# Final expert combine: gathers into idle weight and staging memory with adds on GpSimd and VectorE, plus reordered VectorE table work

A Trainium2 kernel in raw Bass, reviewed for correctness before it was run.

## The reference

~~~python
import numpy as np
import jax
import jax.numpy as jnp
def _softmax(x, axis=-1):
    return jax.nn.softmax(x, axis=axis)
def _gelu(x):
    return jax.nn.gelu(x, approximate=True)
def _silu(x):
    return jax.nn.silu(x)
def _sigmoid(x):
    return jax.nn.sigmoid(x)
def _layernorm(x, axis=-1, eps=1e-05):
    m = jnp.mean(x, axis=axis, keepdims=True)
    v = jnp.var(x, axis=axis, keepdims=True)
    return (x - m) / jnp.sqrt(v + eps)
def _scatter_add(tgt, idx, src, axis=0):
    return tgt.at[idx].add(src)
def _segment_sum(src, seg, n):
    return jax.ops.segment_sum(src, seg, n)
kernel_name = 'mk_pixart_resid_d1_seqx_r4_b0005e'
def setup_inputs(seed: int=0):
    np.random.seed(seed)
    _w = jnp.asarray
    def _rec_inputs():
        import jax
        import jax.numpy as jnp
        _rk = jax.random.key(seed)
        x = -0.0002928 + 1 * jax.random.normal(jax.random.fold_in(_rk, 1), (16, 128, 512), jnp.float32)
        _lenS = 128 - jax.random.randint(jax.random.fold_in(_rk, 7), (16,), 0, max(1, 128 // 4) + 1, jnp.int32)
        _lenS2 = 128 - jax.random.randint(jax.random.fold_in(_rk, 8), (16,), 0, max(1, 128 // 4) + 1, jnp.int32)
        _ctx_2048P = jax.random.normal(jax.random.fold_in(_rk, 11), (16, 16, 512), jnp.float32)
        _ctx_2048c = jax.random.dirichlet(jax.random.fold_in(_rk, 511), 0.3 * jnp.ones((16,), jnp.float32), (16, 128))
        _ctx_2048t = jnp.einsum('bsk,bkd->bsd', _ctx_2048c, _ctx_2048P)
        _ctx_2048t = _ctx_2048t * jax.lax.rsqrt(jnp.mean(jnp.square(_ctx_2048t)) + 1e-12) * 0.953939
        ctx_2048 = -1.39393e-06 + 0.999914 * (_ctx_2048t + 0.3 * jax.random.normal(jax.random.fold_in(_rk, 611), (16, 128, 512), jnp.float32))
        itok_B_779_1933 = jax.random.randint(jax.random.fold_in(_rk, 12), (16,), 779, 1934, jnp.int32)
        return (x, ctx_2048, itok_B_779_1933)
    x, ctx_2048, itok_B_779_1933 = _rec_inputs()
    def _L0_xcond_setup():
        import jax, jax.numpy as jnp
        import numpy as np
        NUM_HEADS = 8
        HEAD_DIM = 64
        AVG_K_LENGTH = 20
        SCALE = 1.0 / (HEAD_DIM ** 0.5 * float(np.log(AVG_K_LENGTH)))
        key = jax.random.key(seed)
        k1, k2, k3, k4 = jax.random.split(key, 4)
        B, HD, LQ, LK = (4, NUM_HEADS * HEAD_DIM, 512, 512)
        q = jax.random.normal(k1, (B, HD, LQ), dtype=jnp.float32)
        k = jax.random.normal(k2, (B, HD, LK), dtype=jnp.float32)
        v = jax.random.normal(k3, (B, HD, LK), dtype=jnp.float32)
        k_length = jax.random.randint(k4, (B,), 128, LK + 1, dtype=jnp.int32)
        return {'q': q, 'k': k, 'v': v, 'k_length': k_length}
    _L0_xcond_all = _L0_xcond_setup()
    _L0_xcond_in = {k: v for k, v in _L0_xcond_all.items() if k in ()}
    del _L0_xcond_all
    def _L0_ffn_setup():
        import jax, jax.numpy as jnp
        import numpy as np
        NUM_ACT = 2
        key = jax.random.key(seed)
        k1, k2, k3, k4, k5 = jax.random.split(key, 5)
        B, S, D, I, E = (4, 128, 512, 1024, 8)
        x = jax.random.normal(k1, (B, S, D), dtype=jnp.float32)
        gate_w = jax.random.normal(k2, (E, D), dtype=jnp.float32) * 0.02
        w1 = jax.random.normal(k3, (E, I, D), dtype=jnp.float32) * 0.02
        w2 = jax.random.normal(k4, (E, D, I), dtype=jnp.float32) * 0.02
        w3 = jax.random.normal(k5, (E, I, D), dtype=jnp.float32) * 0.02
        return {'x': x, 'gate_w': gate_w, 'w1': w1, 'w2': w2, 'w3': w3}
    _L0_ffn_all = _L0_ffn_setup()
    _L0_ffn_in = {k: v for k, v in _L0_ffn_all.items() if k in ('gate_w', 'w1', 'w2', 'w3')}
    del _L0_ffn_all
    return {'x': x, 'ctx_2048': ctx_2048, 'itok_B_779_1933': itok_B_779_1933, 'L0_ffn_gate_w': _L0_ffn_in['gate_w'], 'L0_ffn_w1': _L0_ffn_in['w1'], 'L0_ffn_w2': _L0_ffn_in['w2'], 'L0_ffn_w3': _L0_ffn_in['w3']}
def reference(x, ctx_2048, itok_B_779_1933, L0_ffn_gate_w, L0_ffn_w1, L0_ffn_w2, L0_ffn_w3):
    import jax
    import jax.numpy as jnp
    def _L0_xcond_ref(q, k, v, k_length):
        import jax, jax.numpy as jnp
        import numpy as np
        NUM_HEADS = 8
        HEAD_DIM = 64
        AVG_K_LENGTH = 20
        SCALE = 1.0 / (HEAD_DIM ** 0.5 * float(np.log(AVG_K_LENGTH)))
        b, hd, lq = q.shape
        lk = k.shape[-1]
        d = hd // NUM_HEADS
        qh = q.reshape(b, NUM_HEADS, d, lq)
        kh = k.reshape(b, NUM_HEADS, d, lk)
        vh = v.reshape(b, NUM_HEADS, d, lk)
        s = SCALE * jnp.log(k_length.astype(jnp.float32))[:, None, None, None]
        attn = jnp.einsum('bhdq,bhdk->bhqk', qh, kh)
        attn = jax.nn.softmax(s * attn, axis=-1)
        out = jnp.einsum('bhqk,bhdk->bhdq', attn, vh)
        return out.reshape(b, hd, lq)
    def _L0_ffn_ref(x, gate_w, w1, w2, w3):
        import jax, jax.numpy as jnp
        import numpy as np
        NUM_ACT = 2
        B, S, D = x.shape
        xt = x.reshape(-1, D)
        scores = jnp.einsum('ti,ei->te', xt, gate_w)
        probs = jax.nn.softmax(scores, axis=-1)
        expert_weights, expert_indices = jax.lax.top_k(probs, NUM_ACT)
        expert_weights = expert_weights / expert_weights.sum(axis=-1, keepdims=True)
        x1 = jax.nn.silu(jnp.einsum('ti,eoi->teo', xt, w1))
        x3 = jnp.einsum('ti,eoi->teo', xt, w3)
        expert_outs_all = jnp.einsum('teo,eio->tei', x1 * x3, w2)
        sel = jnp.take_along_axis(expert_outs_all, expert_indices[:, :, None], axis=1)
        out = jnp.einsum('tai,ta->ti', sel, expert_weights)
        return out.reshape(B, S, D)
    x = x + _L0_xcond_ref(_layernorm(x, axis=-1), ctx_2048, ctx_2048, itok_B_779_1933)
    x = x + _L0_ffn_ref(_layernorm(x, axis=-1), L0_ffn_gate_w, L0_ffn_w1, L0_ffn_w2, L0_ffn_w3)
    return x
_drawn_inputs = setup_inputs
def setup_inputs(seed=0):
    import zlib
    import numpy as np
    out = dict(_drawn_inputs(seed))
    spreads = {}
    factors = {}
    for name, (base, spread) in spreads.items():
        noise = np.random.default_rng([zlib.crc32(name.encode()), seed]).standard_normal(out[name].shape)
        drawn = base * np.exp(spread * noise) if base else spread * noise
        out[name] = jnp.asarray(drawn.astype(out[name].dtype))
    for name, factor in factors.items():
        out[name] = (out[name] * factor).astype(out[name].dtype)
    return out
~~~

## The kernel before

This version passed the check below.

Parts that the change does not touch are left out, as marked.

~~~python
from contextlib import ExitStack
import numpy as np
import concourse.bass as bass
from concourse import mybir
ALU = mybir.AluOpType
ACT = mybir.ActivationFunctionType
F32 = mybir.dt.float32
BF16 = mybir.dt.bfloat16
I32 = mybir.dt.int32
U32 = mybir.dt.uint32
AX_X = mybir.AxisListType.X
P = 128
LOOP_FIRST, LOOP_LAST = 2, 6
LEAD = 4
ENGINE_STEPS = {"prep": 10, "keys": 4, "z": 4, "route_a": 6, "route_b": 5}
class Batch:
    def __init__(self, pair, parity, low, high):
        self.pair, self.parity = pair, parity
        self.low, self.high = low, high
    @property
    def n(self):
        return self.pair * 2 + self.parity
# ... lines 23 to 29 left out
class Steps:
    def __init__(self, wait, sem, index, each):
        self.wait, self.sem, self.index, self.each, self.done = wait, sem, index, each, 0
    def step(self, instruction):
        self.done += 1
        instruction.then_inc(self.sem, 1)
        self.wait(self.sem, self.index * self.each + self.done)
    def end(self):
        assert self.done == self.each, (self.done, self.each)
def build(nc, x, ctx_kv, lengths, wpack, gate_t, out):
    B, HD, L = x.shape
    LK = ctx_kv.shape[2]
    H = 8
    DH = HD // H
    E, _, WLEN = wpack.shape
    D = L
    I = WLEN // (3 * D // P)
    KD, KI = D // P, I // P
    assert WLEN == KD * I * 2 + KI * D and HD == P and L == LK == 512
    SCALE = 1.0 / (64 ** 0.5 * float(np.log(20)))
    EPS = 1e-5
    TOK = B * P
    REG = TOK + P
    T = (2 * TOK + E * (P - 1)) // P
    SURE = 2 * TOK // P
    CH = 1024
    NCH = WLEN // CH
    CH2 = 2 * CH
    NCH2 = WLEN // CH2
    KROWS, MROW = 6 * DH, 6 * DH
    ROW = D + 2
    pd = nc.dram_tensor("parts_dram", [B, 2, P, 6, L], BF16, kind="Internal").ap()
    zs = nc.dram_tensor("slots_dram", [E * REG, ROW], F32, kind="Internal").ap()
    ys = nc.dram_tensor("expert_out_dram", [T * P, D], F32, kind="Internal").ap()
    sums_dram = nc.dram_tensor("sums_dram", [B, H, L], F32, kind="Internal").ap()
    recips_dram = nc.dram_tensor("recips_dram", [B, H, L], F32, kind="Internal").ap()
    maxima_dram = nc.dram_tensor("maxima_dram", [B, 2, H * L], BF16, kind="Internal").ap()
    with ExitStack() as cx:
        def sb(name, shape, dt):
            return cx.enter_context(nc.sbuf_tensor(name, shape, dt))
        def pb(name, shape, dt=F32):
            return cx.enter_context(nc.psum_tensor(name, shape, dt))
        def sem(name):
            return cx.enter_context(nc.semaphore(name))
        xres = sb("xres", [P, B, L], F32)
        W = sb("W", [P, 2 * 2 * WLEN], BF16)
        stage = sb("stage", [P, 2, CH], F32)
        ident = sb("ident", [P, P], F32)
        numbers = sb("numbers", [P, E], F32)
        first_rows = sb("first_rows", [P, E], F32)
        margin = sb("margin", [P, 2], F32)
        experts2 = sb("experts2", [P, B, 2], F32)
        rows = sb("rows", [P, B, 2], F32)
        half = 2 * WLEN
        probs = W[:, half:half + 16384].bitcast(F32).rearrange("p (b j k q) -> p b j k q", b=2, j=4, k=2)
        ks = W[:, half + 16384:half + 24576].rearrange("p (b h k) -> p b h k", b=2, h=H)
        U = sb("U", [P, 11264], F32)
        qs = U[:, 0:4096].bitcast(BF16).rearrange("p (b h q) -> p b h q", b=2, h=H)
# ... lines 88 to 134 left out
        gates = sb("gates", [P, T], F32)
        total = sb("total", [P, 1], F32)
        fidx = sb("fidx", [P, B, 2], I32)
        small = U[:, 8192:9216]
        t3 = U[:, 7168:7168 + T * (E - 1)].rearrange("p (t e) -> p t e", e=E - 1)
        c3 = U[:, 7680:7680 + 2 * B * E].rearrange("p (n e) -> p n e", e=E)
        k3 = U[:, 7936:7936 + E * B].rearrange("p (e k) -> p e k", k=B)
        tiles, cum, tbase, base, delta, zero_rows = (small[:, n * E:(n + 1) * E] for n in range(6))
        row_t = small[:, 192:192 + T]
        at_base = small[:, 256:256 + 2 * B]
        until = norm[:, 0:B * B].rearrange("p (b k) -> p b k", k=B)
        cum_b, need_b, odd_b, parts_b = (rest[:, n * B:(n + 1) * B] for n in range(4))
        odd_i = rest[:, 4 * B:5 * B].bitcast(I32)
        hb = U[:, 0:1024].bitcast(BF16).rearrange("p (n s i) -> p n s i", n=2, s=2)
        rows_in = stage[:, :, :].rearrange("p a c -> p (a c)")
        xrow = rows_in[:, 0:2 * ROW].rearrange("p (b d) -> p b d", b=2)
        xb = rows_in[:, 1032:1544].bitcast(BF16).rearrange("p (s d) -> p s d", s=2)
        xT = U[:, 1024:2048].bitcast(BF16).rearrange("p (b s k t) -> p b s k t", b=2, s=2, k=KD)
        act_g = U[:, 2048:3072]
        hbuf = U[:, 3072:4096]
        hT = U[:, 4096:6144].bitcast(BF16).rearrange("p (b n s k t) -> p b n s k t", b=2, n=2, s=2, k=KI // 2)
        yb = U[:, 6144:7168].rearrange("p (b d) -> p b d", b=2)
        stage2 = U[:, 7168:11264].rearrange("p (b c) -> p b c", b=2)
        sc = [pb(f"scores{i}", [P, 512]) for i in range(2)]
        p1 = [pb(f"rows{i}", [P, 1024]) for i in range(2)]
        ob = pb("heads_out", [P, 512])
        misc = pb("misc", [P, 512])
        up = [[p1[0][:, 0:512], p1[1][:, 0:512]], [p1[0][:, 512:1024], p1[1][:, 512:1024]]]
        names = """setup numbered consts rows_set gate_in len_in ln_ready sb_ready table_chain
            prep_steps keys_steps first_keys first_scale first_steps z_steps route_a_steps route_b_steps queries_out keys_out
            sums_out rec_out m_out den_in rec_in m_in cv_in p1_ready p1_used scores_ready exp_done pv_done
            og_ready vt_ps vt_ready u_ready us_ready t_ready x1_ready x1_kept zt_ps zt_ready
            gate_ready gate_used mask_ready rank_ready rank_used idx_ready rec_ready st1_steps
            st2_steps st1_ready st2_ready prep_done z_ready mt_ready m_steps m_ready chunk_steps
            chunk2_steps w_ready tab_ready zero_out tiles_done x_hi x_lo up_ready silu_done h_ready
            h_hi h_lo yb_ready pool_held dve_held sp_held act_held out_done last_ready last_counted needs_ready row_gate margin_ready row_steps gate_steps row_read rows_zero zero_act
            attn_done cnt_ready zero_ready tables_done cv_zero table_prep""".split()
        S = {n: sem(n) for n in names}
        loads = [sem(f"loads{i}") for i in range(2)]
        st_in = [[sem(f"stack{i}{j}") for j in range(2)] for i in range(2)]
        slots_out = [sem(f"slots_out{i}") for i in range(2)]
        w_in = [sem(f"w_in{i}") for i in range(2)]
        w2_in = [sem(f"w2_in{i}") for i in range(2)]
        xrow_in = [sem(f"xrow_in{i}") for i in range(2)]
        xt_in = [sem(f"xt_in{i}") for i in range(2)]
        ht_in = [sem(f"ht_in{i}") for i in range(2)]
        y_out = [sem(f"y_out{i}") for i in range(2)]
        first_in = [sem(f"first_in{i}") for i in range(4)]
        second_in = [sem(f"second_in{i}") for i in range(4)]
        def slots(engine, body):
            for b in range(-3, 2 * LOOP_FIRST):
                body(Batch(b // 2, b % 2, b, b))
            with engine.Fori(LOOP_FIRST, LOOP_LAST) as i:
                for par in range(2):
                    body(Batch(i, par, 2 * LOOP_FIRST + par, 2 * LOOP_LAST - 2 + par))
            for b in range(2 * LOOP_LAST, B + 2):
                body(Batch(b // 2, b % 2, b, b))
        N_CONST = 9
        block = cx.enter_context(nc.Block())
        @block.sync
        def _(sp):
            sp.dma_start(len_i[:, :], lengths.partition_broadcast(P)).then_inc(S["len_in"], 16)
            sp.dma_start(gw[:, :, :], gate_t.rearrange("(k p) e -> p k e", p=P)).then_inc(S["gate_in"], 16)
            def reload(b, half_h):
                heads = slice(4 * half_h, 4 * half_h + 4)
                for n, stacked in enumerate((qs, ks)):
                    sp.dma_start(stacked[0:KROWS, b.parity, heads, :],
                                 pd[bass.ds(b.n, 1), n, 4 * DH * half_h:4 * DH * (half_h + 1)].rearrange(
                                     "o (h d) c q -> (o d c) h q", h=4)).then_inc(st_in[b.parity][half_h], 16)
            def store_parts(b, n):
                dst = pd[bass.ds(b.n, 1), n].rearrange("o p c q -> (o p) c q")
                src = parts[:, b.parity]
                for first, count, part in ((0, 3, 0), (3, 2, 1), (5, 1, 2)):
                    values = src[:, 0:count, :] if n == 0 else \
                        src[:, 3 + part:4 + part, :].to_broadcast([P, count, L])
                    sp.dma_start(dst[:, first:first + count, :], values).then_inc(S[("queries_out", "keys_out")[n]], 16)
            def slot(b):
# ... lines 212 to 237 left out
                if ahead2:
                    sp.wait_ge(S["prep_done"], b.n + 3)
                    sp.nop().then_inc(S["sp_held"], 1)
                    store_parts(pbt, 0)
                    sp.wait_ge(S["keys_out"], b.n * 48 + 144)
                    sp.nop().then_inc(S["sp_held"], 1)
                    sp.wait_ge(S["queries_out"], b.n * 48 + 144)
                    sp.nop().then_inc(S["sp_held"], 1)
                    if b.within(0, B - 1):
                        sp.wait_ge(S["scores_ready"], b.n * 32 + 16)
# ... lines 248 to 252 left out
                if behind:
                    sp.wait_ge(S["rec_out"], b.n * 16)
                    sp.nop().then_inc(S["sp_held"], 1)
                    if b.within(2, B):
                        sp.wait_ge(S["t_ready"], b.n - 1)
                        sp.nop().then_inc(S["sp_held"], 1)
                    sp.dma_start(rb[:, :], recips_dram[bass.ds(pv.n, 1)].rearrange("o h q -> (o h) q")
                                 .unsqueeze(1).to_broadcast([H, DH, L])).then_inc(S["rec_in"], 16)
# ... lines 261 to 276 left out
            def load_row(t, par, later=True):
                if later:
                    sp.wait_ge(S["row_read"], t - 1)
                    sp.nop().then_inc(S["sp_held"], 1)
                r = sp.value_load(tab[0:1, 0, bass.ds(t, 1)], min_val=0, max_val=E * REG - P)
                sp.dma_start(xrow[:, par, :], zs[bass.ds(r, P), :]).then_inc(xrow_in[par], 16)
            def turn_x(t, par, first=False):
                sp.wait_ge(S["x_lo"], t + 1)
                if not first:
                    sp.wait_ge(S["up_ready"], t * 2 - 2)
                sp.nop().then_inc(S["sp_held"], 1)
                sp.dma_start_transpose(xT[:, par].rearrange("p s k t -> p (s k) t"),
                                       xb[:, :, :].rearrange("p s d -> p (s d)")).then_inc(xt_in[par], 16)
            def turn_h(t, par, first=False):
                for n in range(2):
                    sp.wait_ge(S["h_lo"], t * 2 + n + 1)
                    if not first and n == 0:
                        sp.nop().then_inc(S["sp_held"], 1)
                        sp.wait_ge(S["tiles_done"], t)
                    sp.nop().then_inc(S["sp_held"], 1)
                    sp.dma_start_transpose(hT[:, par, n].rearrange("p s k t -> p (s k) t"),
                                           hb[:, n].rearrange("p s i -> p (s i)")).then_inc(ht_in[n], 16)
            def store_tile(t, par):
                sp.wait_ge(S["yb_ready"], t + 1)
                sp.dma_start(ys[bass.ds(t * P, P), :], yb[:, par, :]).then_inc(y_out[par], 16)
            def step(t, par, first=False, x=True, row=True):
                turn_h(t, par, first)
# ... lines 304 to 310 left out
            turn_x(0, 0, first=True)
            sp.wait_ge(S["zero_out"], 16 * (1 + T - SURE + E // 2))
            sp.wait_ge(S["zero_act"], 16 * (E // 2))
            sp.wait_ge(S["tab_ready"], 1)
            load_row(1, 1, later=False)
            load_row(2, 0)
            turn_x(1, 1, first=True)
            load_row(3, 1)
            step(0, 0, first=True)
            with sp.Fori(0, (T - 5) // 2) as i:
                step(i * 2 + 1, 1)
                step(i * 2 + 2, 0)
            step(T - 4, 1, row=False)
            step(T - 3, 0, row=False)
            step(T - 2, 1, x=False, row=False)
            step(T - 1, 0, x=False, row=False)
            store_tile(T - 1, 0)
            for b in range(B):
                sp.wait_ge(second_in[b % 4], b // 4 * 16 + 16)
                sp.dma_start(out[b:b + 1].rearrange("o p d -> p o d"), xres[:, b:b + 1, :]) \
                    .then_inc(S["out_done"], 16)
            sp.wait_ge(S["out_done"], 16 * B)
        @block.gpsimd
        def _(pool):
            g = nc.gpsimd
            def hold(semaphore, value):
                pool.wait_ge(semaphore, value)
                g.nop().then_inc(S["pool_held"], 1)
            c = S["consts"]
            g.memset(mhalf[:, :], -0.5).then_inc(c, 1)
            g.memset(zero[:, :], 0.0).then_inc(c, 1)
            hold(c, 2)
            def constants():
                k = S["setup"]
                g.iota(tio_i[:, :], pattern=[[1, T + 1]], base=0, channel_multiplier=0).then_inc(S["numbered"], 1)
                g.memset(ident[:, :], 0.0).then_inc(k, 1)
                g.memset(selu[:, :, :], 0.0).then_inc(k, 1)
# ... lines 348 to 361 left out
                hold(c, N_CONST)
            def high_low(steps, dst_hi, dst_lo, src, tmp=None, moving=False):
                if moving:
                    steps.step(g.tensor_tensor(dst_hi, src, zero[:, :].to_broadcast(src.shape), ALU.add))
# ... lines 366 to 374 left out
            def slot(b):
# ... lines 376 to 403 left out
                if b.within(1, 1):
                    for n in range(2):
                        pool.dma_start(stage[:, n, :], wpack[0, :, n * CH:(n + 1) * CH]).then_inc(w_in[n], 16)
                if b.within(2, 1 + NCH):
                    n = b.n - 2
# ... lines 409 to 427 left out
                if pv2.within(0, B - 1):
                    hold(S["idx_ready"], b.n - 1)
                    g.tensor_copy(z[:, b.parity, D + 1:D + 2],
                                  experts2[:, bass.ds(pv2.n, 1), 0:1].rearrange("p o a -> p (o a)")) \
                        .then_inc(S["row_steps"], 1)
                    hold(S["row_steps"], b.n - 1)
                    hold(S["row_gate"], b.n - 1)
                    for a in range(2):
                        pool.indirect_dma_start(
                            out=zs[:, :], out_offset=bass.IndirectOffsetOnAxis(ap=idx[:, b.parity, a:a + 1], axis=0),
                            in_=z[:, b.parity, :], in_offset=None).then_inc(slots_out[b.parity], 16)
                if b.within(0, 0):
                    g.memset(z[:, 0, :], 0.0).then_inc(S["rows_zero"], 1)
                    hold(S["rows_zero"], 1)
                    pool.dma_start(zs[0:P, :], z[:, 0, :]).then_inc(S["zero_out"], 16)
                    for t in range(SURE, T):
                        pool.dma_start(ys[t * P:(t + 1) * P, :], z[:, 0, 0:D]).then_inc(S["zero_out"], 16)
                pv = b.plus(-1)
                if pv.within(0, B - 1):
                    hold(S["us_ready"], b.n)
                    hold(S["rec_in"], b.n * 16)
                    g.tensor_tensor(us[:, :], us[:, :], rb[:, :], ALU.mult).then_inc(S["t_ready"], 1)
                    hold(S["t_ready"], b.n)
                    xr = xres[:, bass.ds(pv.n, 1), :].rearrange("p o q -> p (o q)")
# ... lines 452 to 466 left out
            def expert(e, e_par):
# ... lines 468 to 472 left out
                for ch in range(NCH2):
                    steps = Steps(hold, S["chunk2_steps"], (e - 1) * NCH2 + ch, 2)
                    hold(w2_in[ch % 2], (e - 1) * (8 * NCH2) + (16 * (ch // 2) + 16))
                    col = e_par * half + ch * CH2
                    high_low(steps, W[:, col:col + CH2], W[:, col + WLEN:col + WLEN + CH2], stage2[:, ch % 2, :])
                    steps.end()
                    if ch + 2 < NCH2:
                        load(ch + 2)
                g.nop().then_inc(S["w_ready"], 1)
            hold(S["cv_zero"], 1)
            hold(S["zero_ready"], 1)
            for e in range(0, E, 2):
                r = pool.value_load(etab[0:1, 0, e:e + 1], min_val=0, max_val=E * REG - P)
                pool.dma_start(zs[bass.ds(r, P), :], cv[:, :]).then_inc(S["zero_out"], 16)
            hold(S["attn_done"], 1)
            hold(S["tables_done"], 1)
            for par in range(2):
                hold(xt_in[par], 16)
            expert(1, 1)
            with pool.Fori(1, E // 2) as i:
                for par in range(2):
                    e = i * 2 + par
                    last = pool.value_load(etab[0:1, 1, bass.ds(e - 2, 1)], min_val=1, max_val=T + 1)
                    hold(S["tiles_done"], last)
                    expert(e, par)
            hold(S["needs_ready"], 1)
            hold(S["x1_kept"], B)
            def add(b, a, landed):
                pool.indirect_dma_start(
                    out=xres[:, b, :], out_offset=None, in_=ys[:, :],
                    in_offset=bass.IndirectOffsetOnAxis(ap=fidx[:, b, a:a + 1], axis=0), compute_op=ALU.add) \
                    .then_inc(landed[b % 4], 16)
            def add_second(b):
                hold(first_in[b % 4], b // 4 * 16 + 16)
                add(b, 1, second_in)
            for b in range(B):
                for par in range(2):
                    stored = pool.value_load(btab[0:1, par, b:b + 1], min_val=16, max_val=16 * ((T + 1) // 2))
                    hold(y_out[par], stored)
                if b >= 4:
                    hold(second_in[b % 4], b // 4 * 16)
                add(b, 0, first_in)
                if b >= 2:
                    add_second(b - 2)
            add_second(B - 2)
            add_second(B - 1)
        @block.scalar
        def _(act):
            s = nc.scalar
            act.wait_ge(S["len_in"], 16)
            s.activation(len_f[:, :], len_i[:, :], ACT.Copy).then_inc(S["ln_ready"], 1)
            act.wait_ge(S["ln_ready"], 1)
            s.activation(sb_col[:, :], len_f[:, :], ACT.Ln).then_inc(S["ln_ready"], 1)
            def slot(b):
                nb, pv, pv2 = b.plus(1), b.plus(-1), b.plus(-2)
                full, behind = b.within(0, B - 1), pv.within(0, B - 1)
                if b.within(-2, -2):
                    act.wait_ge(S["consts"], 2)
                    for rows_ in (W[96:128, half + 16384:half + 24576], U[96:128, 0:4096].bitcast(BF16)):
                        s.activation(rows_, zero[96:128, 0:1].to_broadcast([32, 8192]), ACT.Copy) \
                            .then_inc(S["rows_set"], 1)
                    act.wait_ge(S["rows_set"], 3)
                    s.activation(ks[MROW:MROW + 2], ks[MROW:MROW + 2], ACT.Copy, bias=1.0).then_inc(S["rows_set"], 1)
                def exps(w, us_):
                    if not full:
                        return
                    for u in us_:
                        j, kk = u // 2, u % 2
# ... lines 541 to 567 left out
                if pv.within(0, B - 1):
                    act.wait_ge(S["u_ready"], b.n)
                    if pv.within(1, B - 1):
                        act.wait_ge(S["z_ready"], b.n - 1)
                        s.nop().then_inc(S["act_held"], 1)
                        act.wait_ge(S["x1_kept"], b.n - 1)
                    s.activation(us[:, :], misc[:, :], ACT.Copy).then_inc(S["us_ready"], 1)
                exps(1, range(4, 8))
                if pv2.within(0, B - 1):
                    act.wait_ge(S["margin_ready"], b.n - 1)
                    s.activation(z[:, b.parity, D:D + 1], margin[:, b.parity:b.parity + 1], ACT.Exp) \
                        .then_inc(S["row_gate"], 1)
                exps(2, range(6))
                if full:
# ... lines 582 to 585 left out
                if pv.within(0, B - 1):
                    act.wait_ge(S["x1_ready"], b.n)
                    s.activation(xres[:, bass.ds(pv.n, 1), :].rearrange("p o q -> p (o q)"), us[:, :], ACT.Copy) \
                        .then_inc(S["x1_kept"], 1)
            slots(act, slot)
            s.activation(len_f[:, 0:1], zero[:, :], ACT.Silu).then_inc(S["table_prep"], 1)
            act.wait_ge(S["cv_zero"], 1)
            act.wait_ge(S["zero_ready"], 1)
            for e in range(1, E, 2):
                r = act.value_load(etab[0:1, 0, e:e + 1], min_val=0, max_val=E * REG - P)
                act.dma_start(zs[bass.ds(r, P), :], cv[:, :]).then_inc(S["zero_act"], 16)
            def x_high(t, par, first=False):
                act.wait_ge(xrow_in[par], (t - par) * 8 + 16)
# ... lines 599 to 618 left out
        def _(dve):
            v = nc.vector
            dve.wait_ge(S["ln_ready"], 2)
            v.tensor_scalar(sb_col[:, :], sb_col[:, :], SCALE, None, ALU.mult).then_inc(S["sb_ready"], 1)
            def number():
                dve.wait_ge(S["consts"], N_CONST)
# ... lines 625 to 635 left out
            def slot(b):
# ... lines 637 to 651 left out
                if routes:
                    a_steps = Steps(dve.wait_ge, S["route_a_steps"], pv2.n, ENGINE_STEPS["route_a"])
                    dve.wait_ge(S["gate_ready"], b.n - 1)
                    two = experts2[:, bass.ds(pv2.n, 1), :].rearrange("p o a -> p (o a)")
                    v.nop().then_inc(S["dve_held"], 1)
                    a_steps.step(v.max(sorted8[:, :], misc[:, 0:E]))
                    v.nop().then_inc(S["dve_held"], 1)
                    a_steps.step(v.max_index(order8[:, :], sorted8[:, :], misc[:, 0:E]))
                    v.nop().then_inc(S["gate_used"], 1)
                maxima(range(2, 3))
                if routes:
                    a_steps.step(v.tensor_tensor(margin[:, b.parity:b.parity + 1], sorted8[:, 1:2], sorted8[:, 0:1],
                                                 ALU.subtract))
                    v.nop().then_inc(S["margin_ready"], 1)
                    a_steps.step(v.tensor_copy(two, order8[:, 0:2]))
                    a_steps.step(v.tensor_tensor(masks[:, :, :], numbers[:, :].unsqueeze(1).to_broadcast([P, 2, E]),
# ... lines 668 to 673 left out
                if lb.within(0, B - 1):
# ... lines 675 to 681 left out
                    dve.wait_ge(S["st1_steps"], b.n + 4)
                    v.nop().then_inc(S["dve_held"], 1)
                    v.bn_aggr(mv1[:, lb.parity, :], st1[:, :]).then_inc(S["st1_ready"], 1)
                maxima(range(6, 7))
# ... lines 686 to 700 left out
                if routes:
                    row = rows[:, bass.ds(pv2.n, 1), :].rearrange("p o a -> p (o a)")
                    b_steps.step(v.tensor_reduce(row, place[:, 0:2, :], AX_X, ALU.add))
                    if b.within(4, B + 1):
                        dve.wait_ge(slots_out[pv2.parity], pv2.pair * 32)
                    v.nop().then_inc(S["dve_held"], 1)
                    b_steps.step(v.tensor_copy(idx[:, b.parity, :], row))
                    b_steps.end()
# ... lines 709 to 745 left out
                if pv.within(0, B - 1):
# ... lines 747 to 752 left out
                    if pv.within(1, B - 1):
                        dve.wait_ge(S["z_ready"], b.n - 1)
                    v.nop().then_inc(S["dve_held"], 1)
                    v.bn_aggr(mv2[:, :], st2[:, :]).then_inc(S["st2_ready"], 1)
                maxima(range(14, 15))
# ... lines 758 to 761 left out
            def take_y(t, par, early=False):
                dve.wait_ge(S["tiles_done"], t + 2)
                if not early:
                    dve.wait_ge(y_out[par], (t - par) * 8)
                v.tensor_scalar(yb[:, par, :], ob[:, :], gates[:, bass.ds(t, 1)], None, ALU.mult).then_inc(S["yb_ready"], 1)
            def x_low(t, par):
                dve.wait_ge(S["x_hi"], t + 1)
                v.tensor_tensor(xb[:, 1, :], xrow[:, par, 0:D], xb[:, 0, :], ALU.subtract).then_inc(S["x_lo"], 1)
            def row_gates(t, par):
                other, first = xrow[:, par, D:D + 1], xrow[:, par, D + 1:D + 2]
                own = gates[:, bass.ds(t, 1)]
                v.tensor_scalar(own, first, expt[:, bass.ds(t, 1)], other, ALU.is_equal, ALU.max) \
                    .then_inc(S["gate_steps"], 1)
                v.tensor_scalar(total[:, :], other, 1.0, None, ALU.add).then_inc(S["row_read"], 1)
                dve.wait_ge(S["row_read"], t + 1)
                v.nop().then_inc(S["dve_held"], 1)
                v.reciprocal(total[:, :], total[:, :]).then_inc(S["gate_steps"], 1)
                dve.wait_ge(S["gate_steps"], t * 3 + 2)
                v.nop().then_inc(S["dve_held"], 1)
                v.tensor_tensor(own, own, total[:, :], ALU.mult).then_inc(S["gate_steps"], 1)
                dve.wait_ge(S["gate_steps"], t * 3 + 3)
                v.nop().then_inc(S["dve_held"], 1)
            st = Steps(dve.wait_ge, S["table_chain"], 1, 7)
            link = st.step
            dve.wait_ge(S["pv_done"], 4 * B)
            chosen = experts2[:, :, :].rearrange("p b a -> p (b a)").unsqueeze(2)
            link(v.tensor_tensor(c3, numbers[:, :].unsqueeze(1).to_broadcast([P, 2 * B, E]),
                                 chosen.to_broadcast([P, 2 * B, E]), ALU.is_equal))
            link(v.tensor_tensor(last_b[:, :], c3[:, 0:2 * B:2, E - 1], c3[:, 1:2 * B:2, E - 1], ALU.add))
            v.nop().then_inc(S["last_ready"], 1)
            dve.wait_ge(S["cnt_ready"], 1)
            cnt = misc[:, 0:E]
            link(v.tensor_tensor(zero_rows, cnt, first_rows[:, :], ALU.add))
            link(v.tensor_copy(etab[:, 0, 1:E], zero_rows[:, 1:E]))
            link(v.tensor_scalar(etab[:, 0, 0:1], zero_rows[:, 0:1], float(P), None, ALU.max))
            v.nop().then_inc(S["zero_ready"], 1)
            link(v.tensor_tensor(k3, cnt.unsqueeze(2).to_broadcast([P, E, B]),
                                 tile_at[:, :].unsqueeze(1).to_broadcast([P, E, B]), ALU.is_gt))
            link(v.tensor_reduce(tiles, k3, AX_X, ALU.add))
            link(v.tensor_tensor(upto[:, :, :], upto[:, :, :], tiles.unsqueeze(1).to_broadcast([P, E, E]), ALU.mult))
            link(v.tensor_reduce(cum, upto[:, :, :], AX_X, ALU.add))
            link(v.tensor_scalar(etab[:, 1, :], cum, 1.0, None, ALU.add))
            link(v.tensor_tensor(t3, tio[:, 0, 0:T].unsqueeze(2).to_broadcast([P, T, E - 1]),
                                 cum[:, 0:E - 1].unsqueeze(1).to_broadcast([P, T, E - 1]), ALU.is_ge))
# ... lines 806 to 825 left out
            def tile(t, par, first=False, early=False, x=True):
                for n in range(2):
                    half_h = hbuf[:, n * 512:(n + 1) * 512]
                    dve.wait_ge(S["silu_done"], t * 2 + n + 1)
                    if not first:
                        dve.wait_ge(S["h_lo"], t * 2 + n - 1)
                    v.tensor_tensor(half_h, up[n][1], act_g[:, n * 512:(n + 1) * 512], ALU.mult) \
                        .then_inc(S["h_ready"], 1)
                    dve.wait_ge(S["h_ready"], t * 2 + n + 1)
                    if not first:
                        dve.wait_ge(ht_in[n], t * 16)
                    v.tensor_copy(hb[:, n, 0, :], half_h).then_inc(S["h_hi"], 1)
                    dve.wait_ge(S["h_hi"], t * 2 + n + 1)
                    v.tensor_tensor(hb[:, n, 1, :], half_h, hb[:, n, 0, :], ALU.subtract).then_inc(S["h_lo"], 1)
                if x:
                    x_low(t + 2, par)
                    row_gates(t + 2, par)
                if not first:
                    take_y(t - 1, 1 - par, early)
            def stores_needed():
                order = tio[:, 0, 0:B]
                dve.wait_ge(S["last_counted"], 1)
                link(v.tensor_tensor(until, order.unsqueeze(2).to_broadcast([P, B, B]),
                                     order.unsqueeze(1).to_broadcast([P, B, B]), ALU.is_ge))
                link(v.tensor_tensor(until, until, sc[0][:, 0:B].unsqueeze(1).to_broadcast([P, B, B]), ALU.mult))
                link(v.tensor_reduce(cum_b, until, AX_X, ALU.add))
                link(v.tensor_tensor(until, cum_b.unsqueeze(2).to_broadcast([P, B, B]),
                                     tio[:, 1, 0:B].unsqueeze(1).to_broadcast([P, B, B]), ALU.is_gt))
                link(v.tensor_reduce(need_b, until, AX_X, ALU.add))
                link(v.tensor_scalar(need_b, need_b, before_last[:, 0:1], None, ALU.add))
                link(v.tensor_copy(odd_i, need_b))
                link(v.tensor_scalar(odd_i, odd_i, 1, None, ALU.bitwise_and))
                link(v.tensor_copy(odd_b, odd_i))
                for par, op in enumerate((ALU.add, ALU.subtract)):
                    link(v.tensor_tensor(parts_b, need_b, odd_b, op))
                    link(v.tensor_scalar(btab[:, par, :], parts_b, 8.0, None, ALU.mult))
                v.nop().then_inc(S["needs_ready"], 1)
            x_low(1, 1)
            row_gates(0, 0)
            row_gates(1, 1)
            tile(0, 0, first=True)
            tile(1, 1, early=True)
            stores_needed()
            tile(2, 0, early=True)
            with dve.Fori(1, (T - 3) // 2) as i:
                tile(i * 2 + 1, 1)
                tile(i * 2 + 2, 0)
            tile(T - 2, 1, x=False)
            tile(T - 1, 0, x=False)
            take_y(T - 1, 0)
        @block.tensor
        def _(pe):
            m = nc.tensor
            pe.wait_ge(S["consts"], N_CONST)
            pe.wait_ge(S["gate_in"], 16)
            def slot(b):
                nb, pv, pv2 = b.plus(1), b.plus(-1), b.plus(-2)
                full, ahead = b.within(0, B - 1), nb.within(0, B - 1)
                behind = pv.within(0, B - 1)
                def rows_unit(i):
                    k = (i + LEAD) % 16
                    bb = nb if i + LEAD < 16 else b.plus(2)
                    if not bb.within(0, B - 1):
                        return
                    hh, qh = k // 2, k % 2
                    if k % 8 == 0:
                        pe.wait_ge(st_in[bb.parity][k // 8], bb.pair * 32 + 32)
                    if k >= 2 or bb.within(1, B - 1):
                        pe.wait_ge(S["p1_used"], bb.n * 16 + (k - 1))
# ... lines 895 to 990 left out
            m.matmul(misc[:, 0:E], onesb[:, :], mask_sum[:, :], start=True, stop=True).then_inc(S["cnt_ready"], 1)
            pe.wait_ge(S["last_ready"], 1)
            m.matmul(sc[0][:, 0:B], onesb[:, :], last_b[:, :], start=True, stop=True).then_inc(S["last_counted"], 1)
            def split_products(bank, part_of, w_off, n_chunks, stride, col):
                for k in range(n_chunks):
# ... lines 996 to 1019 left out
            def down_tile(t, par, first=False):
# ... lines 1021 to 1023 left out
                if not first:
                    pe.wait_ge(S["yb_ready"], t)
                ins = split_products(ob[:, :], lambda s_part, k: hT[:, par, k // 4, s_part, k % 4, :], off, KI, D,
                                     2 * KD * I)
                ins.then_inc(S["tiles_done"], 1)
            def maybe_tile(t, par):
# ... lines 1030 to 1034 left out
                with pe.Else():
# ... lines 1036 to 1041 left out
                    with pe.Else():
                        for n in range(2):
                            pe.wait_ge(ht_in[n], t * 16)
                        pe.wait_ge(S["yb_ready"], t - 1)
                        m.nop().then_inc(S["tiles_done"], 1)
                    pe.wait_ge(S["h_ready"], t * 2 + 2)
# ... lines 1048 to 1065 left out
            with pe.Else():
                for n in range(2):
                    pe.wait_ge(ht_in[n], T * 16)
                pe.wait_ge(S["yb_ready"], T - 1)
                m.nop().then_inc(S["tiles_done"], 1)
def kernel(x, ctx_2048, itok_B_779_1933, L0_ffn_gate_w, L0_ffn_w1, L0_ffn_w2, L0_ffn_w3):
# ... lines 1072 to 1086 left out
    args = [nc.dram_tensor(n, a.shape, mybir.dt.from_np(a.dtype), kind="ExternalInput").ap() for n, a in arrays.items()]
    out = nc.dram_tensor("out_dram", arrays["x_dram"].shape, F32, kind="ExternalOutput").ap()
# ... lines 1089 to 1092 left out
~~~

## The change

The version replaces the accumulating indirect DMAs into `xres` by plain gathers of the two expert rows per token. They land in memory the last expert no longer needs: the even half of `W` for batches 0 to 11 and the `stage2` part of `U` for batches 12 to 15. GpSimd adds the first `OWN = 6` batches while later gathers run, and VectorE adds the other ten after its last tile, so no batch waits for two chained DMA accumulates. `stores_needed()` moves ahead of the tiles, and the last gate product becomes a `tensor_scalar`.

~~~diff
--- before.py
+++ after.py
@@ -57,8 +57,9 @@
     CH2 = 2 * CH
     NCH2 = WLEN // CH2
     KROWS, MROW = 6 * DH, 6 * DH
     ROW = D + 2
+    OWN = 6
     pd = nc.dram_tensor("parts_dram", [B, 2, P, 6, L], BF16, kind="Internal").ap()
     zs = nc.dram_tensor("slots_dram", [E * REG, ROW], F32, kind="Internal").ap()
     ys = nc.dram_tensor("expert_out_dram", [T * P, D], F32, kind="Internal").ap()
     sums_dram = nc.dram_tensor("sums_dram", [B, H, L], F32, kind="Internal").ap()
@@ -154,8 +155,10 @@
         hbuf = U[:, 3072:4096]
         hT = U[:, 4096:6144].bitcast(BF16).rearrange("p (b n s k t) -> p b n s k t", b=2, n=2, s=2, k=KI // 2)
         yb = U[:, 6144:7168].rearrange("p (b d) -> p b d", b=2)
         stage2 = U[:, 7168:11264].rearrange("p (b c) -> p b c", b=2)
+        in_w = W[:, 0:half].bitcast(F32).rearrange("p (b a d) -> p b a d", b=12, a=2)
+        in_u = U[:, 7168:11264].rearrange("p (b a d) -> p b a d", b=4, a=2)
         sc = [pb(f"scores{i}", [P, 512]) for i in range(2)]
         p1 = [pb(f"rows{i}", [P, 1024]) for i in range(2)]
         ob = pb("heads_out", [P, 512])
         misc = pb("misc", [P, 512])
@@ -166,9 +169,9 @@
             og_ready vt_ps vt_ready u_ready us_ready t_ready x1_ready x1_kept zt_ps zt_ready
             gate_ready gate_used mask_ready rank_ready rank_used idx_ready rec_ready st1_steps
             st2_steps st1_ready st2_ready prep_done z_ready mt_ready m_steps m_ready chunk_steps
             chunk2_steps w_ready tab_ready zero_out tiles_done x_hi x_lo up_ready silu_done h_ready
-            h_hi h_lo yb_ready pool_held dve_held sp_held act_held out_done last_ready last_counted needs_ready row_gate margin_ready row_steps gate_steps row_read rows_zero zero_act
+            h_hi h_lo yb_ready pool_held dve_held sp_held act_held comb_steps comb_done own_steps own_done out_done last_ready last_counted needs_ready row_gate margin_ready row_steps gate_steps row_read rows_zero zero_act
             attn_done cnt_ready zero_ready tables_done cv_zero table_prep""".split()
         S = {n: sem(n) for n in names}
         loads = [sem(f"loads{i}") for i in range(2)]
         st_in = [[sem(f"stack{i}{j}") for j in range(2)] for i in range(2)]
@@ -178,18 +181,19 @@
         xrow_in = [sem(f"xrow_in{i}") for i in range(2)]
         xt_in = [sem(f"xt_in{i}") for i in range(2)]
         ht_in = [sem(f"ht_in{i}") for i in range(2)]
         y_out = [sem(f"y_out{i}") for i in range(2)]
-        first_in = [sem(f"first_in{i}") for i in range(4)]
-        second_in = [sem(f"second_in{i}") for i in range(4)]
+        g_in = [sem(f"g_in{i}") for i in range(8)]
         def slots(engine, body):
             for b in range(-3, 2 * LOOP_FIRST):
                 body(Batch(b // 2, b % 2, b, b))
             with engine.Fori(LOOP_FIRST, LOOP_LAST) as i:
                 for par in range(2):
                     body(Batch(i, par, 2 * LOOP_FIRST + par, 2 * LOOP_LAST - 2 + par))
             for b in range(2 * LOOP_LAST, B + 2):
                 body(Batch(b // 2, b % 2, b, b))
+        def gathered(b):
+            return in_w[:, b] if b < 12 else in_u[:, b - 12]
         N_CONST = 9
         block = cx.enter_context(nc.Block())
         @block.sync
         def _(sp):
@@ -325,9 +329,12 @@
             step(T - 2, 1, x=False, row=False)
             step(T - 1, 0, x=False, row=False)
             store_tile(T - 1, 0)
             for b in range(B):
-                sp.wait_ge(second_in[b % 4], b // 4 * 16 + 16)
+                if b < OWN:
+                    sp.wait_ge(S["own_done"], b + 1)
+                else:
+                    sp.wait_ge(S["comb_done"], b - OWN + 1)
                 sp.dma_start(out[b:b + 1].rearrange("o p d -> p o d"), xres[:, b:b + 1, :]) \
                     .then_inc(S["out_done"], 16)
             sp.wait_ge(S["out_done"], 16 * B)
         @block.gpsimd
@@ -495,28 +502,30 @@
                     last = pool.value_load(etab[0:1, 1, bass.ds(e - 2, 1)], min_val=1, max_val=T + 1)
                     hold(S["tiles_done"], last)
                     expert(e, par)
             hold(S["needs_ready"], 1)
-            hold(S["x1_kept"], B)
-            def add(b, a, landed):
-                pool.indirect_dma_start(
-                    out=xres[:, b, :], out_offset=None, in_=ys[:, :],
-                    in_offset=bass.IndirectOffsetOnAxis(ap=fidx[:, b, a:a + 1], axis=0), compute_op=ALU.add) \
-                    .then_inc(landed[b % 4], 16)
-            def add_second(b):
-                hold(first_in[b % 4], b // 4 * 16 + 16)
-                add(b, 1, second_in)
-            for b in range(B):
+            def gather(b):
                 for par in range(2):
                     stored = pool.value_load(btab[0:1, par, b:b + 1], min_val=16, max_val=16 * ((T + 1) // 2))
                     hold(y_out[par], stored)
-                if b >= 4:
-                    hold(second_in[b % 4], b // 4 * 16)
-                add(b, 0, first_in)
-                if b >= 2:
-                    add_second(b - 2)
-            add_second(B - 2)
-            add_second(B - 1)
+                for a in range(2):
+                    pool.indirect_dma_start(
+                        out=gathered(b)[:, a, :], out_offset=None, in_=ys[:, :],
+                        in_offset=bass.IndirectOffsetOnAxis(ap=fidx[:, b, a:a + 1], axis=0)) \
+                        .then_inc(g_in[b % 8], 16)
+            def combine(b):
+                hold(g_in[b % 8], b // 8 * 32 + 32)
+                if b == 0:
+                    hold(S["x1_kept"], B)
+                g.tensor_tensor(xres[:, b, :], xres[:, b, :], gathered(b)[:, 0, :], ALU.add) \
+                    .then_inc(S["own_steps"], 1)
+                hold(S["own_steps"], b + 1)
+                g.tensor_tensor(xres[:, b, :], xres[:, b, :], gathered(b)[:, 1, :], ALU.add) \
+                    .then_inc(S["own_done"], 1)
+            for b in range(B):
+                gather(b)
+                if 2 <= b < OWN + 2:
+                    combine(b - 2)
         @block.scalar
         def _(act):
             s = nc.scalar
             act.wait_ge(S["len_in"], 16)
@@ -777,9 +786,9 @@
                 v.nop().then_inc(S["dve_held"], 1)
                 v.reciprocal(total[:, :], total[:, :]).then_inc(S["gate_steps"], 1)
                 dve.wait_ge(S["gate_steps"], t * 3 + 2)
                 v.nop().then_inc(S["dve_held"], 1)
-                v.tensor_tensor(own, own, total[:, :], ALU.mult).then_inc(S["gate_steps"], 1)
+                v.tensor_scalar(own, own, total[:, 0:1], None, ALU.mult).then_inc(S["gate_steps"], 1)
                 dve.wait_ge(S["gate_steps"], t * 3 + 3)
                 v.nop().then_inc(S["dve_held"], 1)
             st = Steps(dve.wait_ge, S["table_chain"], 1, 7)
             link = st.step
@@ -859,21 +868,29 @@
                 for par, op in enumerate((ALU.add, ALU.subtract)):
                     link(v.tensor_tensor(parts_b, need_b, odd_b, op))
                     link(v.tensor_scalar(btab[:, par, :], parts_b, 8.0, None, ALU.mult))
                 v.nop().then_inc(S["needs_ready"], 1)
+            stores_needed()
             x_low(1, 1)
             row_gates(0, 0)
             row_gates(1, 1)
             tile(0, 0, first=True)
             tile(1, 1, early=True)
-            stores_needed()
             tile(2, 0, early=True)
             with dve.Fori(1, (T - 3) // 2) as i:
                 tile(i * 2 + 1, 1)
                 tile(i * 2 + 2, 0)
             tile(T - 2, 1, x=False)
             tile(T - 1, 0, x=False)
             take_y(T - 1, 0)
+            dve.wait_ge(S["x1_kept"], B)
+            for b in range(OWN, B):
+                dve.wait_ge(g_in[b % 8], b // 8 * 32 + 32)
+                v.tensor_tensor(xres[:, b, :], xres[:, b, :], gathered(b)[:, 0, :], ALU.add) \
+                    .then_inc(S["comb_steps"], 1)
+                dve.wait_ge(S["comb_steps"], b - OWN + 1)
+                v.tensor_tensor(xres[:, b, :], xres[:, b, :], gathered(b)[:, 1, :], ALU.add) \
+                    .then_inc(S["comb_done"], 1)
         @block.tensor
         def _(pe):
             m = nc.tensor
             pe.wait_ge(S["consts"], N_CONST)
~~~

## The check

The check is the build for the chip, then a run in the instruction-level simulator with its race detector on. The run must end, and the outputs must be finite and agree with the reference within bounds. The ways it can end:

A. it passes
B. a data race: two accesses to the same memory (SBUF, PSUM or DRAM) that nothing orders, a PSUM bank conflict among them
C. a semaphore race: a wait that different increments can meet, or an increment or clear that is not ordered with a wait and can change what the wait sees
D. deadlock or hang: instructions wait on each other for ever, whether the build finds the cycle, the simulator stops, or the run times out
E. NaN or inf turns up in an output or on the way
F. wrong values: finite, but they differ from the reference by more than the check allows
G. a read of memory that was never written or still holds another tile's data, or an access out of bounds
H. the build refuses the kernel: no space, an operand or instruction that the hardware rules do not allow, or a check of the builder such as low-precision accumulation
I. the chip stops the program with an error

## The review, before the run

The sizes are B=16, E=8, D=512, WLEN=12288, half=24576 and T=39.

**Shapes.** `in_w` holds 24576 bf16 = 12288 fp32 = 12·2·512. `in_u` holds 4096 fp32 = 4·2·512. Both fit exactly. The change adds four semaphores net, for about 124 in all.

**`in_w` over `W[:, 0:half]`.** This half last holds expert 6; expert 7 uses the other half. Each gather first does `hold(y_out[par], stored)`. `need_b` adds `before_last`, which by its name and use is the tile count before the last expert, to the last expert's tiles. Every expert 6 tile is therefore stored before any gather starts. The chain is matmul, `tiles_done`, `take_y`, `yb_ready`, store, `y_out`. Safe.

**`in_u` over `stage2`.** GpSimd held `w2_in` for every chunk of expert 7 and waited out each `Steps.step` before reaching the gathers. The tables in this range are dead after `tables_done`. Safe.

**`xres`.** GpSimd holds `x1_kept` at B before its first add and VectorE waits for it before its loop. The batches are disjoint between the engines. The second add waits on `own_steps` at b+1 or `comb_steps` at b-OWN+1, and SP stores only after `own_done` or `comb_done` at matching counts. Safe.

**`stores_needed()` moved.** It needs `last_counted`, which TensorE gives after `last_ready`, already incremented in the table chain. There is no cycle, and the `table_chain` link counts keep their order. It now writes `norm`, `rest` and `btab` before the zero-row DMAs are known to have ended. That matters only if one of them shares bytes with `cv`, whose definition is not shown. A small risk.

**`row_gates`.** `total[:, 0:1]` is a legal per-partition scalar, and its reciprocal is awaited by `gate_steps` at t·3+2. Safe.

**`g_in`, the least trusted place.** There are eight semaphores for sixteen batches, and each gather adds 2·16 = 32 to `g_in[b % 8]`. Batches b and b+8 share one, so it ends at 64. A wait at 64 needs all four DMAs and is unambiguous. A wait at 32 is sound only if both DMAs of batch b have landed before gather(b+8) is issued.

- For b = 0 to 5, GpSimd itself runs `hold(g_in[b % 8], b // 8 * 32 + 32)` in `combine(b)` at loop trip b+2. Gather(b+8) comes six trips later, so the two are ordered.
- For b = 6 and 7 there is no combine on GpSimd, because the loop stops at `if 2 <= b < OWN + 2`. VectorE waits `g_in[6] >= 32` and `g_in[7] >= 32` after its last tile. GpSimd issues gather(14) and gather(15) on these semaphores without waiting for gather(6) or gather(7), or for VectorE.

The only holds in gather(14) are on `y_out`, which says nothing about `g_in[6]`. One DMA of batch 6 and one of batch 14, or a mixture of their per-engine increments, can therefore make 32. Sharing the GpSimd queue does not help. The Trainium skill's page on DMA (DMA: Bandwidth & Descriptors) says the SDMA engines finish independently and that two in-flight DMAs sharing a semaphore can pass a wait early.

The old code guarded this very case: `hold(second_in[b % 4], b // 4 * 16)` preceded `add(b, ...)` for b >= 4. The new code drops that guard and puts nothing in its place for 6 and 7. In simulated time gather(6) probably lands well before gather(14), so values would likely be right. A detector that works by ordering should still object to the wait at 32.

**Numerics.** These are two fp32 adds in the old order, with no new precision loss. The gathers write every byte the adds read.

Chances: A 0.19, B 0.08, C 0.65, D 0.02, E 0.01, F 0.02, G 0.01, H 0.02, I 0.00.

Forecast: C

## The result

The version failed with a semaphore race.

~~~text
SemaphoreRace: DVE (I-5767) waits for semaphore $222 g_in6 >= 32, which can be met by Pool (I-2779) (incremented it to 16), Pool (I-2782) (incremented it to 32) and also by Pool (I-3015) (incremented it to 48), Pool (I-3018) (incremented it to 64): on hardware the wait may pass after either.
~~~

## The repair

A later version passed the same check. Against the failing version:

~~~diff
--- before.py
+++ after.py
@@ -176,19 +176,19 @@
         loads = [sem(f"loads{i}") for i in range(2)]
         st_in = [[sem(f"stack{i}{j}") for j in range(2)] for i in range(2)]
         slots_out = [sem(f"slots_out{i}") for i in range(2)]
         w_in = [sem(f"w_in{i}") for i in range(2)]
         w2_in = [sem(f"w2_in{i}") for i in range(2)]
         xrow_in = [sem(f"xrow_in{i}") for i in range(2)]
         xt_in = [sem(f"xt_in{i}") for i in range(2)]
         ht_in = [sem(f"ht_in{i}") for i in range(2)]
         y_out = [sem(f"y_out{i}") for i in range(2)]
-        g_in = [sem(f"g_in{i}") for i in range(8)]
+        g_in = [sem(f"g_in{i}") for i in range(B)]
         def slots(engine, body):
             for b in range(-3, 2 * LOOP_FIRST):
                 body(Batch(b // 2, b % 2, b, b))
             with engine.Fori(LOOP_FIRST, LOOP_LAST) as i:
                 for par in range(2):
                     body(Batch(i, par, 2 * LOOP_FIRST + par, 2 * LOOP_LAST - 2 + par))
             for b in range(2 * LOOP_LAST, B + 2):
                 body(Batch(b // 2, b % 2, b, b))
         def gathered(b):
@@ -505,21 +505,21 @@
             hold(S["needs_ready"], 1)
             def gather(b):
                 for par in range(2):
                     stored = pool.value_load(btab[0:1, par, b:b + 1], min_val=16, max_val=16 * ((T + 1) // 2))
                     hold(y_out[par], stored)
                 for a in range(2):
                     pool.indirect_dma_start(
                         out=gathered(b)[:, a, :], out_offset=None, in_=ys[:, :],
                         in_offset=bass.IndirectOffsetOnAxis(ap=fidx[:, b, a:a + 1], axis=0)) \
-                        .then_inc(g_in[b % 8], 16)
+                        .then_inc(g_in[b], 16)
             def combine(b):
-                hold(g_in[b % 8], b // 8 * 32 + 32)
+                hold(g_in[b], 32)
                 if b == 0:
                     hold(S["x1_kept"], B)
                 g.tensor_tensor(xres[:, b, :], xres[:, b, :], gathered(b)[:, 0, :], ALU.add) \
                     .then_inc(S["own_steps"], 1)
                 hold(S["own_steps"], b + 1)
                 g.tensor_tensor(xres[:, b, :], xres[:, b, :], gathered(b)[:, 1, :], ALU.add) \
                     .then_inc(S["own_done"], 1)
             for b in range(B):
                 gather(b)
@@ -878,19 +878,19 @@
             tile(2, 0, early=True)
             with dve.Fori(1, (T - 3) // 2) as i:
                 tile(i * 2 + 1, 1)
                 tile(i * 2 + 2, 0)
             tile(T - 2, 1, x=False)
             tile(T - 1, 0, x=False)
             take_y(T - 1, 0)
             dve.wait_ge(S["x1_kept"], B)
             for b in range(OWN, B):
-                dve.wait_ge(g_in[b % 8], b // 8 * 32 + 32)
+                dve.wait_ge(g_in[b], 32)
                 v.tensor_tensor(xres[:, b, :], xres[:, b, :], gathered(b)[:, 0, :], ALU.add) \
                     .then_inc(S["comb_steps"], 1)
                 dve.wait_ge(S["comb_steps"], b - OWN + 1)
                 v.tensor_tensor(xres[:, b, :], xres[:, b, :], gathered(b)[:, 1, :], ALU.add) \
                     .then_inc(S["comb_done"], 1)
         @block.tensor
         def _(pe):
             m = nc.tensor
             pe.wait_ge(S["consts"], N_CONST)
~~~

## Which parts matter

Each of these was run through the same check:

- only the part of the repair at lines 185 to 185 (from `g_in = [sem(f"g_in{i}") for i in range(8)]`) of the failing version: failed with a semaphore race, as before
- only the part of the repair at lines 514 to 516 (from `.then_inc(g_in[b % 8], 16)`) of the failing version: was refused by the build ("IndexError: list index out of range /   line 1106, in kernel: build(nc, *args, out) /   line 340, in build: @block.gpsimd")
- only the part of the repair at lines 887 to 887 (from `dve.wait_ge(g_in[b % 8], b // 8 * 32 + 32)`) of the failing version: was refused by the build ("IndexError: list index out of range /   line 1106, in kernel: build(nc, *args, out) /   line 627, in build: @block.vector")
- the repair without its part at lines 185 to 185 (from `g_in = [sem(f"g_in{i}") for i in range(8)]`) of the failing version: was refused by the build ("IndexError: list index out of range /   line 1106, in kernel: build(nc, *args, out) /   line 340, in build: @block.gpsimd")
- the repair without its part at lines 514 to 516 (from `.then_inc(g_in[b % 8], 16)`) of the failing version: failed with a semaphore race, as before
- the repair without its part at lines 887 to 887 (from `dve.wait_ge(g_in[b % 8], b // 8 * 32 + 32)`) of the failing version: deadlocked ("DeadlockException: Deadlock detected! / simulate(): machine quiescent with 17 timeline(s) still parked — deadlock: /   core 0 I-11061: parked on SemWait { wait: SyncWait { sync_type: semaphore, id: 97, ant_name: Some("barrier_Pool_Activation_PE_DVE_SP_release"), wait_mode: sem_ge_imm, wait_value: Some(1), wait_reg: None }, receive_overhead_ns: 4 }")

## Why

Eight semaphores serve sixteen batches. Each gather issues two indirect DMAs with `.then_inc(g_in[b % 8], 16)`, so batch b adds 32 to a semaphore that batch b+8 also raises by 32. Batches 6 and 14 share `g_in[6]`. In the order GpSimd issues them, the four increments bring it to 16 and 32 (batch 6), then 48 and 64 (batch 14). Those are the four values in the message.

VectorE's closing loop starts at `OWN` = 6. Its first trip computes `b // 8 * 32 + 32` = 32 and waits for `g_in[6]` at 32. This is the only VectorE wait for that semaphore at that value, so it is the wait the tool reports.

The wait at 32 is sound only if gather(14) cannot be issued until gather(6) has landed. For batches 0 to 5, GpSimd provides that order itself. `combine(b)` holds `g_in[b % 8]` at 32 on trip b+2, six trips before gather(b+8). The condition `if 2 <= b < OWN + 2` ends those combines at batch 5. For batches 6 and 14, the holds inside the gathers are on `y_out`, and the combines of batches 4 and 5 that run between them hold `g_in[4]`, `g_in[5]` and `own_steps`; none of these says anything about `g_in[6]`. VectorE's wait holds nothing back on GpSimd. Increments from both batches can therefore make up the 32.

By the same count, batches 7 and 15 have the same fault on `g_in[7]`. The printed message names `g_in6` alone, so that one is not shown. Waits at 64 are sound, because 64 is the full total of a shared semaphore.

The repair gives every batch its own semaphore, with three parts that belong together: the list of B semaphores, the increment and GpSimd hold on `g_in[b]`, and the VectorE wait on `g_in[b]` at 32. Each semaphore now receives exactly 2·16 = 32, so the wait needs both DMAs of its own batch. That cures the fault and does not merely silence the check.

The part runs agree:

- A longer list alone left the sharing in place, and the race stayed.
- Either indexing part alone, or the repair without the longer list, ran off the eight-entry list at build.
- Without the increment part, batches 6 and 14 still share `g_in[6]`, and the race stayed.
- Without the VectorE part, the run deadlocked. In code order, the GpSimd block comes first and raises `g_in[0]` only in gather(0), to 32. The VectorE block comes later, and its trip b = 8 waits for `g_in[0]` at 64, which never comes. The printed text counts 17 parked timelines and names one instruction, parked on a barrier, so this explanation is by count.

A smaller repair would be a GpSimd `hold(g_in[b % 8], 32)` at the start of gather(b) for b >= 8, not run. The earlier version passed with that shape: GpSimd held `second_in` at the previous count while SP waited for it.

The destination memory for the gathers, the two-add order, the early `stores_needed()` and the `tensor_scalar` in `row_gates` are unchanged in the passing version and have nothing to do with the failure.

The evidence does not show that any wait passed early in the simulated run.

## On a chip

It could do harm: the Trainium skill's page "DMA: Bandwidth & Descriptors" says that each of the 16 engines posts its own +1 and that DMAs in flight on one semaphore can fill the count early, with stale reads observed on trn2 in one test program. Eight engines finished with all four DMAs would already give 32 while the other eight had yet to land batch 6, and VectorE would add stale bytes into `xres`. VectorE reaches this wait only after its last tile, so how often that would happen is not shown.

## The review in hindsight

The review was right in both letter and place. The deciding step was to count where the GpSimd combines end: "For b = 6 and 7 there is no combine on GpSimd". It set that against which engine issues gather(14) and what that engine waits for. It separated the safe batches 0 to 5 from 6 and 7, and it noticed that the old hold on `second_in` had no successor for 6 and 7.

One detail is loose. Its first example, one whole DMA of batch 6 and one whole DMA of batch 14 making 32, does not fit the DMA page it names. There, an engine's semaphore write lands only after that engine's earlier writes. The mixture of per-engine increments, which it also gives, is the case that page supports. The conclusion is unaffected.

## What to carry to other kernels

When DMAs that can be in flight together share a semaphore, a wait below its final total needs proof that the issuer cannot start the later DMA before the earlier one has landed. A wait on another engine does not by itself hold the issuer back, nor does sharing a queue. When work is split between engines, check each index on both sides of the split, since the wait that ordered reuse may have moved away from the issuer. When moving to one semaphore per buffer, change the list, the increments and the thresholds together.
